# A change to a kernel

A Trainium2 kernel in raw Bass. Each change is traced through the code before it is run; then its result is given, and at the end why.

## The inputs

The reference program's inputs, by name, type and shape:

~~~text
x: float32 [32, 256, 256]
condB_t: float32 [32]
itok_B_34_63: int32 [32]
fside_Bx16xSxS_0: float32 [32, 16, 256, 256]
itok_B_0_7: int32 [32]
condB_dt: float32 [32]
mask_Bx1xSxS_bk0: bool [32, 1, 256, 256]
L0_cond_W1: float32 [128, 512]
L0_cond_b1: float32 [512]
L0_cond_W2: float32 [512, 512]
L0_cond_b2: float32 [512]
L0_cond_Wsc: float32 [512, 256]
L0_cond_bsc: float32 [256]
L0_cond_Wsh: float32 [512, 256]
L0_cond_bsh: float32 [256]
L0_cond_gamma: float32 [256, 256]
L0_cond_beta: float32 [256, 256]
L0_cond_W_in: float32 [256, 256]
L0_cond_b_in: float32 [256]
L0_cond_W_out: float32 [256, 256]
L0_cond_b_out: float32 [256]
L1_cond_W_ada: float32 [256, 512]
L1_cond_b_ada: float32 [512]
L1_cond_Wq: float32 [256, 256]
L1_cond_bq: float32 [256]
L1_cond_Wk: float32 [256, 256]
L1_cond_bk: float32 [256]
L1_cond_Wv: float32 [256, 256]
L1_cond_bv: float32 [256]
L1_cond_Wo: float32 [256, 256]
L1_cond_bo: float32 [256]
L1_cond_W1: float32 [256, 1024]
L1_cond_b1: float32 [1024]
L1_cond_W2: float32 [1024, 256]
L1_cond_b2: float32 [256]
L1_cond_g2: float32 [256]
L1_cond_beta2: float32 [256]
L2_cond_Wi: float32 [8, 256, 1024]
L2_cond_bi: float32 [8, 1024]
L2_cond_Wo: float32 [8, 1024, 256]
L2_cond_bo: float32 [8, 256]
L2_cond_gamma: float32 [8, 256]
L2_cond_beta: float32 [8, 256]
L3_cond_A_grid: float32 [2, 256, 256]
L3_cond_B_grid: float32 [3, 256, 256]
~~~

## The kernel

This version passes the check below. Parts that the changes do not touch are left out, as marked.

~~~python
import math
from contextlib import ExitStack
import concourse.bass as bass
import numpy as np
from concourse import mybir
BATCHES, SEQ, DIM, HEADS, FF, EXPERTS = 32, 256, 256, 16, 1024, 8
NOISE = 128
P = 128
HD = DIM // HEADS
CH = DIM // P
FC = FF // P
HEADS_PER_CHUNK = P // HD
HEADS_PER_GROUP = 4
GROUPS = HEADS // HEADS_PER_GROUP
RING = 3
BIAS_BUFFERS = 2
COEFS = K_MIXED, K_RIGHT, K_LEFT, K_ROW, K_MIDDLE, K_SECOND = range(6)
PARTS = 2
PV_LAG = 2
TWO_PI = 2.0 * math.pi
ROUND = 12582912.0
COND = 4 * CH
def stencil_matrices():
    first = np.zeros((SEQ, SEQ), np.float32)
    second = np.zeros((SEQ, SEQ), np.float32)
    for i in range(1, SEQ - 1):
        first[i, i - 1], first[i, i + 1] = -0.5, 0.5
        second[i, i - 1], second[i, i], second[i, i + 1] = 1.0, -2.0, 1.0
    first[0, :3] = (-1.5, 2.0, -0.5)
    first[-1, -3:] = (0.5, -2.0, 1.5)
    second[0, :4] = (2.0, -5.0, 4.0, -1.0)
    second[-1, -4:] = (-1.0, 4.0, -5.0, 2.0)
    return first, second
def build_program(nc, d, out):
    f32, f32r, i32, u8 = mybir.dt.float32, mybir.dt.float32r, mybir.dt.int32, mybir.dt.uint8
    ALU, ACT, AX = mybir.AluOpType, mybir.ActivationFunctionType, mybir.AxisListType
    PE_, DVE_ = nc.tensor, nc.vector
    ctx = ExitStack()
    with ctx:
        def sb(name, shape, dt=f32):
            return ctx.enter_context(nc.sbuf_tensor(name, [P] + shape, dt))
        def bank(name):
            return ctx.enter_context(nc.psum_tensor(name, [P, CH, DIM], f32))
        def sem(name):
            return ctx.enter_context(nc.semaphore(name))
        w_in, w_out = sb("w_in", [CH, DIM]), sb("w_out", [CH, DIM])
# ... lines 47 to 49 left out
        w_ff1, w_ff2 = sb("w_ff1", [CH, FF]), sb("w_ff2", [FC, DIM])
# ... lines 51 to 57 left out
        cols = sb("cols", [44])
# ... lines 59 to 61 left out
        cond_all, cond = sb("cond_all", [BATCHES, COND]), sb("cond", [COND])
        dt_all, dt = sb("dt_all", [BATCHES]), sb("dt", [1])
        expert = ctx.enter_context(nc.sbuf_tensor("expert", [1, BATCHES], i32))
        B_OUT, B_V, B_O, B_FF2 = range(4)
        C_BIN, C_BK, C_G2, C_BETA2, C_BQ, C_FF1 = 0, 2, 4, 6, 8, 10
        C_B1, C_B2, C_BSC, C_BSH, C_ADA = 18, 22, 26, 28, 30
        C_FREQ0, C_FREQ1, C_EVEN, C_ODD, C_PHASE = 34, 35, 36, 37, 38
        NEG_HALF = 0
        xT, mask_u8 = sb("xT", [CH, SEQ]), sb("mask_u8", [CH, SEQ], u8)
        bias = sb("bias", [BIAS_BUFFERS, HEADS_PER_GROUP, CH, SEQ])
        stat6, stat2, stat4 = sb("stat6", [CH, 6]), sb("stat2", [CH, 2]), sb("stat4", [4])
        varA, rstdA = sb("varA", [CH]), sb("rstdA", [CH])
        half_w, gate = sb("half_w", [CH, SEQ]), sb("gate", [CH, SEQ])
        h1 = sb("h1", [CH, SEQ])
# ... lines 76 to 78 left out
        x1T, x1T_kept_sb = sb("x1T", [CH, SEQ]), half_w
# ... lines 80 to 84 left out
        statB6, statB2 = sb("statB6", [CH, 6]), sb("statB2", [CH, 2])
        varB, rstdB = sb("varB", [CH]), sb("rstdB", [CH])
        x2_bias, xn2, hT = sb("x2_bias", [CH, DIM]), sb("xn2", [CH, DIM]), sb("hT", [CH, SEQ])
        hidden = sb("hidden", [FC, SEQ])
        x2, x3, x3_bias, x3T = gate, xn2, x2_bias, hT
        y = sb("y", [CH, DIM])
        f, field = y, x3
        q_parts, k_parts = sb("q_parts", [PARTS, CH, SEQ], f32r), sb("k_parts", [PARTS, CH, SEQ], f32r)
        prod = sb("prod", [3, CH, DIM])
        diff = sb("diff", [2, CH, DIM])
        edge = sb("edge", [2, CH, 2, 4])
        res = sb("res", [CH, DIM])
        S = [bank("S0"), bank("S1")]
        T = [bank("T0"), bank("T1")]
        C = bank("C")
        G = [bank("G0"), bank("G1")]
        F = bank("F")
# ... lines 102 to 111 left out
        t_i = ctx.enter_context(nc.sbuf_tensor("t_i", [P, BATCHES], i32))
# ... lines 113 to 125 left out
        with nc.Block() as block:
            @block.sync
            def _(sp):
                sp.dma_start(cols[:, :], d["cols"]).then_inc(cond_loaded, 16)
                sp.dma_start(t_f[:, 0, :], d["condB_t"].rearrange("(a n) -> a n", a=1).to_broadcast([P, BATCHES])).then_inc(cond_loaded, 16)
                sp.dma_start(t_i[:, :], d["itok_B_34_63"].rearrange("(a n) -> a n", a=1).to_broadcast([P, BATCHES])).then_inc(cond_loaded, 16)
                sp.dma_start(dt_all[:, :], d["condB_dt"].rearrange("(a n) -> a n", a=1).to_broadcast([P, BATCHES])).then_inc(cond_loaded, 16)
                sp.dma_start(s_w1, d["L0_cond_W1"]).then_inc(cond_loaded, 16)
                sp.dma_start(s_select, d["select"]).then_inc(select_loaded, 16)
                for dst, name in stage_loads:
                    sp.dma_start(dst, d[name].rearrange("(c p) n -> p c n", p=P)).then_inc(cond_loaded, 16)
                for a in range(2):
                    sp.dma_start(grids[:, a, :, :], d["L3_cond_A_grid"][a, :, :].rearrange("(c p) n -> p c n", p=P)).then_inc(cond_loaded, 16)
                for a in range(3):
                    sp.dma_start(grids[:, 2 + a, :, :], d["L3_cond_B_grid"][a, :, :].rearrange("(c p) n -> p c n", p=P)).then_inc(cond_loaded, 16)
                sp.dma_start(w_q[:, :, :], d["L1_cond_Wq"].rearrange("(c p) n -> p c n", p=P)).then_inc(w_q_loaded, 16)
                for dst, name in weight_loads:
                    sp.dma_start(dst[:, :, :], d[name].rearrange("(c p) n -> p c n", p=P)).then_inc(weights_loaded, 16)
                for a, name in enumerate(("L0_cond_b_out", "L1_cond_bv", "L1_cond_bo", "L1_cond_b2")):
                    sp.dma_start(rows[:, a, :], d[name].rearrange("(a n) -> a n", a=1).to_broadcast([P, DIM])).then_inc(weights_loaded, 16)
                sp.dma_start(expert[:, :], d["itok_B_0_7"].rearrange("(a n) -> a n", a=1)).then_inc(expert_loaded, 16)
                sp.wait_ge(expert_loaded, 16)
                sp.wait_ge(weights_loaded, 16 * (len(weight_loads) + 4))
            @block.gpsimd
            def _(pool):
                pool.memset(ident[:, :], 0.0).then_inc(ident_zeroed, 1)
                pool.memset(mean_w[:, :], 1.0 / P).then_inc(tables_made, 1)
                pool.memset(consts[:, 0:4], -0.5).then_inc(ex1_free, 1)
                pool.memset(consts[:, 4:8], -0.5).then_inc(ex2_free, 1)
                pool.memset(consts[:, 8:16], -0.5).then_inc(ex_small_free, 1)
                pool.memset(edge_coef[:, :, :, :, :], 0.0).then_inc(edges_cleared, 1)
                pool.memset(v_band[:, :, :].bitcast(f32), 0.0).then_inc(band_cleared, 1)
                pool.wait_ge(ident_zeroed, 1)
                pool.affine_select(out=ident[:, :], in_=ident[:, :], compare_op=ALU.not_equal, fill=1.0,
                                   base=0, pattern=[[-1, P]], channel_multiplier=1).then_inc(tables_made, 1)
            @block.vector
            def _(dve):
# ... lines 163 to 221 left out
                N = DIM
# ... lines 223 to 235 left out
            def _(act):
                act.wait_ge(angles_ready, 1)
                act.activation(emb[:, 0:3, :], ang[:, 12:15, :], ACT.Sin).then_inc(sines_ready, 1)
                act.wait_ge(select_loaded, 16)
                act.activation(select[:, :, :, :].rearrange("p a i n -> p (a i n)"), s_select, ACT.Copy)
                act.wait_ge(silu_half, 1)
                act.activation(emb[:, 5:7, :], emb[:, 3:5, :], ACT.Tanh).then_inc(silu_tanh, 1)
                act.wait_ge(silu_half, 2)
                act.activation(hid[:, 4:8, :], hid[:, 0:4, :], ACT.Tanh).then_inc(silu_tanh, 1)
            @block.tensor
            def _(pe):
                pe.wait_ge(cond_loaded, 16 * 14)
                pe.wait_ge(emb_ready, 1)
                for c in range(4):
                    last = pe.matmul(G[0][:, 0, c * BATCHES:(c + 1) * BATCHES], s_w1[:, c * P:(c + 1) * P], emb[:, 0, :], start=True, stop=True)
                last.then_inc(mlp_mm, 1)
                for c in range(4):
                    for k in range(2):
                        pe.matmul(F[:, 1, c * BATCHES:(c + 1) * BATCHES], s_ada[:, k, c * P:(c + 1) * P], emb[:, 1 + k, :], start=k == 0, stop=k == 1)
                pe.wait_ge(mlp_act, 1)
                for c in range(4):
                    for k in range(4):
                        last = pe.matmul(G[1][:, 0, c * BATCHES:(c + 1) * BATCHES], s_w2[:, k, c * P:(c + 1) * P], hid[:, 8 + k, :], start=k == 0, stop=k == 3)
                last.then_inc(mlp_mm, 1)
                pe.wait_ge(mlp_act, 2)
                for w, base in ((s_wsc, 0), (s_wsh, 2)):
                    for c in range(2):
                        for k in range(4):
                            last = pe.matmul(F[:, 0, (base + c) * BATCHES:(base + c + 1) * BATCHES], w[:, k, c * P:(c + 1) * P], hid[:, 12 + k, :], start=k == 0, stop=k == 3)
                last.then_inc(mlp_mm, 1)
        xT_loaded, x_loaded, mask_loaded = sem("xT_loaded"), sem("x_loaded"), sem("mask_loaded")
# ... lines 267 to 269 left out
        bias_free = [sem(f"bias_free{g}") for g in range(GROUPS)]
        stored = sem("stored")
        momentsA1_ready, momentsA2_ready, act1_ready, act2_ready, xn_ready, xn2_ready, x3_ready = (sem(n) for n in (
            "momentsA1_ready", "momentsA2_ready", "act1_ready", "act2_ready", "xn_ready", "xn2_ready", "x3_ready"))
        q_parts_ready, k_parts_ready, v_read, v_band_ready, k_stacked, probsT_ready, attnT_ready, expert_read = (sem(n) for n in (
            "q_parts_ready", "k_parts_ready", "v_read", "v_band_ready", "k_stacked", "probsT_ready", "attnT_ready", "expert_read"))
        probs_ready = sem("probs_ready")
        hT_ready, ff1_ready, x1T_ready, x3T_ready, q_stacked, ex_hidden_ready = (sem(n) for n in (
            "hT_ready", "ff1_ready", "x1T_ready", "x3T_ready", "q_stacked", "ex_hidden_ready"))
        stats1_done, stats2_done, proj_done, mm2_done, ff2_done, v_done = (sem(n) for n in (
            "stats1_done", "stats2_done", "proj_done", "mm2_done", "ff2_done", "v_done"))
        scores_done, k_select_done, attnT_done, ex2_done, stencil_done = (sem(n) for n in (
            "scores_done", "k_select_done", "attnT_done", "ex2_done", "stencil_done"))
        probsT_done, mm1_done, hT_done, ff1_done, x1T_done, x3T_done, qk_done, q_select_done, ex1_done = (sem(n) for n in (
            "probsT_done", "mm1_done", "hT_done", "ff1_done", "x1T_done", "x3T_done", "qk_done", "q_select_done", "ex1_done"))
# ... lines 285 to 288 left out
        varA_ready, rstdA_ready, varB_ready, rstdB_ready, varY_ready, rstdY_ready, x_bias_ready, x2_bias_ready = (sem(n) for n in (
            "varA_ready", "rstdA_ready", "varB_ready", "rstdB_ready", "varY_ready", "rstdY_ready", "x_bias_ready", "x2_bias_ready"))
        bias_masked, x3_for_bias, x3_bias_ready, y_ready, f_ready, edges_ready, terms_ready = (sem(n) for n in (
            "bias_masked", "x3_for_bias", "x3_bias_ready", "y_ready", "f_ready", "edges_ready", "terms_ready"))
        inner_ready, x1T_kept = sem("inner_ready"), sem("x1T_kept")
        AHEAD = 2
        LATER = HEADS - AHEAD
        def settle(eng, counts):
            for s, n in counts:
                eng.sem_inc(s, -n)
        def sync_body(sp, front, attention, tail):
            used = []
            def reuse(s):
                sp.wait_ge(s, 1)
                used.append(s)
            def chunked(src, b):
                return d[src][bass.ds(b, 1), :, :].rearrange("a (c p) n -> p (a c) n", p=P)
            def load_bias(b, g, free):
                if free is not None:
                    reuse(bias_free[free])
                src = d["fside"][bass.ds(b, 1), g, :, :].rearrange("a p (h c n) -> p (a h) c n", h=HEADS_PER_GROUP, c=CH)
                sp.dma_start(bias[:, g % BIAS_BUFFERS, :, :, :], src).then_inc(bias_loaded[g], 16)
            later = not (isinstance(front, int) and front == 0)
            if front is not None:
                if later:
                    reuse(xT_free)
                sp.dma_start(xT[:, :, :], chunked("xT", front)).then_inc(xT_loaded, 16)
                if later:
                    reuse(x_free)
# ... lines 318 to 344 left out
        def transposes(pe, dst, src):
            for c in range(CH):
                for r in range(CH):
                    last = pe.transpose(dst[:, c, r * P:(r + 1) * P], src[:, r, c * P:(c + 1) * P], ident[:, :])
            return last
        def feature_major(pe, dst, w, srcT):
            for c in range(CH):
                for k in range(CH):
                    last = pe.matmul(dst[:, c, :], w[:, k, c * P:(c + 1) * P], srcT[:, k, :], start=k == 0, stop=k == CH - 1)
            return last
        def row_major(pe, dst, srcT, w, r, chunks):
            for k in range(chunks):
                last = pe.matmul(dst[:, r, :], srcT[:, k, r * P:(r + 1) * P], w[:, k, :], start=k == 0, stop=k == chunks - 1)
            return last
        def tensor_body(pe, front, attention, tail):
            def hidden_layer(w, srcT, done, read, groups):
                for j in groups:
                    if j >= 2:
                        pe.wait_ge(read, j - 1)
                    for u in range(CH):
                        c = CH * j + u
                        for k in range(CH):
                            last = pe.matmul(G[(j + 1) % 2][:, u, :], w[:, k, c * P:(c + 1) * P], srcT[:, k, :], start=k == 0, stop=k == CH - 1)
                    last.then_inc(done, 1)
            def scores(h):
                part = P // 2 * (h % 2)
                for r in range(CH):
                    last = pe.matmul(S[h % 2][:, r, :], q_stack[part:part + P // 2, h // 2, r * P:(r + 1) * P],
                                     k_stack[part:part + P // 2, h // 2, :], start=True, stop=True)
                last.then_inc(scores_done, 1)
            def values(h):
                g, j = h // HEADS_PER_GROUP, h % HEADS_PER_GROUP
                pe.wait_ge(probsT_ready, h + 1)
                if j == 0 and g > 0:
                    pe.wait_ge(attnT_ready, g)
                at = P * h + 32 * (HEADS_PER_GROUP - 1 - j)
                for k in range(CH):
                    for part in (1, 0):
                        first, final = k == 0 and part == 1, k == CH - 1 and part == 0
                        last = pe.matmul(C[:, g % 2, :], v_band[:, k, at:at + P], probsT[:, part, h % RING, k, :],
                                         start=first and j == 0, stop=final and j == HEADS_PER_GROUP - 1)
                if j == HEADS_PER_GROUP - 1:
                    last.then_inc(attnT_done, 1)
            def stack(dst, parts, patterns, i):
                for c in range(CH):
                    for a in range(PARTS):
                        last = pe.matmul(dst[:, c, :], select[:, patterns[a], i, :], parts[:, a, c, :], start=a == 0, stop=a == 1)
                return last
            for h in range(HEADS):
                if h == HEADS - 2 and front:
                    settle(pe, [(s, 1) for s in (momentsA1_ready, act1_ready, momentsA2_ready, act2_ready, xn_ready, x1T_ready, q_parts_ready)])
                if h == HEADS - 2 and tail:
                    settle(pe, [(s, 1) for s in (xn2_ready, hT_ready, x3_ready, x3T_ready)] + ([(expert_read, 1)] if front else [])
                           + [(ff1_ready, 4), (ex1_loaded, 16), (ex2_loaded, 16), (ex_hidden_ready, 4)])
                if attention:
                    pe.wait_ge(probs_ready, h + 1)
                    transposes(pe, T[h % 2], probs[:, h % RING, :, :]).then_inc(probsT_done, 1)
                    if h + AHEAD < HEADS:
                        scores(h + AHEAD)
                    if h >= PV_LAG:
                        values(h - PV_LAG)
                if h == 0 and tail:
                    pe.wait_ge(xn2_ready, 1)
                    transposes(pe, G[0], xn2).then_inc(hT_done, 1)
                if h == 1 and front:
                    pe.wait_ge(momentsA1_ready, 1)
                    pe.matmul(F[:, 0, 0:2], mean_w[:, :], stat4[:, 0:2], start=True, stop=True).then_inc(stats1_done, 1)
                if h == 1 and tail:
                    pe.wait_ge(hT_ready, 1)
                    hidden_layer(w_ff1, hT, ff1_done, ff1_ready, (0, 1))
                if h == 2 and tail:
                    hidden_layer(w_ff1, hT, ff1_done, ff1_ready, (2, 3))
                if h == 3 and tail:
                    pe.wait_ge(ff1_ready, 4)
                    row_major(pe, G[1], hidden, w_ff2, 0, FC)
                if h == 4 and front:
                    pe.wait_ge(act1_ready, 1)
                    feature_major(pe, F, w_in, gate).then_inc(mm1_done, 1)
                if h == 5 and front:
                    pe.wait_ge(momentsA2_ready, 1)
                    pe.matmul(F[:, 0, 0:2], mean_w[:, :], stat4[:, 2:4], start=True, stop=True).then_inc(stats2_done, 1)
                if h == 5 and tail:
                    row_major(pe, G[1], hidden, w_ff2, 1, FC).then_inc(ff2_done, 1)
                if h == 6 and front:
                    pe.wait_ge(act2_ready, 1)
                    for r in range(CH):
                        last = row_major(pe, F, gate, w_out, r, CH)
                    last.then_inc(mm2_done, 1)
                if h == 6 and tail:
                    pe.wait_ge(x3_ready, 1)
                    transposes(pe, G[0], x3).then_inc(x3T_done, 1)
                if h == 7 and tail:
                    pe.wait_ge(x3T_ready, 1)
                    pe.wait_ge(ex1_loaded, 16)
                    hidden_layer(w_ex1, x3T, ex1_done, ex_hidden_ready, (0, 1))
                if h == 8 and tail:
                    hidden_layer(w_ex1, x3T, ex1_done, ex_hidden_ready, (2, 3))
                if h == 9 and tail:
                    pe.wait_ge(ex2_loaded, 16)
                    pe.wait_ge(ex_hidden_ready, 4)
                    row_major(pe, G[1], hidden, w_ex2, 0, FC)
                if h == 9 and front:
                    pe.wait_ge(xn_ready, 1)
                    transposes(pe, F, x0).then_inc(x1T_done, 1)
                if h == 10 and front:
                    pe.wait_ge(x1T_ready, 1)
                    feature_major(pe, F, w_q, x1T).then_inc(qk_done, 1)
                if h == 11 and tail:
                    row_major(pe, G[1], hidden, w_ex2, 1, FC).then_inc(ex2_done, 1)
                if h == 12 and front:
                    pe.wait_ge(q_parts_ready, 1)
# ... lines 456 to 458 left out
                if h == 13 and front:
                    if tail:
                        pe.wait_ge(expert_read, 1)
                    feature_major(pe, G[1], w_k, x1T).then_inc(qk_done, 1)
                if h >= HEADS - 2 and front:
                    stack(S[h % 2], q_parts, (0, 1), h % 2).then_inc(q_select_done, 1)
# ... lines 465 to 510 left out
        def v_places(r, part):
            lo = P - 32 + HD * part
            return v_band[:, r, :].rearrange("p (h x) -> p h x", x=P)[:, 0:HEADS, lo:lo + HD]
        def v_heads(src, r):
            return src[:, r, :].rearrange("p (h e) -> p h e", e=HD)
        def scalar_body(act, front, attention, tail):
            def affine(dst, src, scale, shift):
                for c in range(CH):
                    last = act.activation(dst[:, c, :], src[:, c, :], ACT.Identity,
                                          bias=shift[:, c:c + 1], scale=scale[:, c:c + 1] if scale is not None else 1.0)
                return last
            def softmax(h, k):
                for r in range(CH):
                    act.wait_ge(logits_ready, CH * k + r + 1)
                    p = probs[:, h % RING, r, :]
                    last = act.activation(p, p, ACT.Exp, scale=-1.0, bias=neg_max[:, h % 2, r, h:h + 1], accum_out=denom[:, r, h:h + 1])
                last.then_inc(exp_done, 1)
                if h % HEADS_PER_GROUP == HEADS_PER_GROUP - 1:
                    act.drain().then_inc(bias_free[h // HEADS_PER_GROUP], 1)
            def query_stack(i):
                act.wait_ge(q_select_done, i + 1)
                act.activation(q_stack[:, i::4, :], S[i % 2][:, :, :], ACT.Copy).then_inc(q_stacked, 1)
            def qk_high(parts, src, bias_cols, k):
                act.wait_ge(qk_done, k)
                affine(parts[:, 0, :, :], src, None, bias_cols).then_inc(qk_high_ready, 1)
            for h in range(HEADS):
                if h == HEADS - 2 and front:
                    settle(act, [(half_ready, 2), (mm1_done, 1), (x1T_done, 1), (qk_done, 2)] + ([(x1T_kept, 1)] if attention else []))
                if h == HEADS - 2 and tail is not None:
                    settle(act, [(hT_done, 1), (ff1_done, 4), (x3T_done, 1), (ex_cols_loaded, 16), (ex1_done, 4)])
                if attention:
                    act.wait_ge(probsT_done, h + 1)
                    act.activation(probsT[:, 0, h % RING, :, :], T[h % 2][:, :, :], ACT.Copy).then_inc(probsT_high_ready, 1)
                    if h + AHEAD < HEADS:
                        softmax(h + AHEAD, h)
                if h == 0 and tail is not None:
                    act.wait_ge(hT_done, 1)
                    affine(hT, G[0], cols[:, C_G2:C_G2 + CH], cols[:, C_BETA2:C_BETA2 + CH]).then_inc(hT_ready, 1)
                if h == 1 and tail is not None:
                    for j in range(4):
                        act.wait_ge(ff1_done, j + 1)
                        for u in range(CH):
                            c = CH * j + u
                            last = act.activation(hidden[:, c, :], G[(j + 1) % 2][:, u, :], ACT.Gelu_apprx_sigmoid, bias=cols[:, C_FF1 + c:C_FF1 + c + 1])
                        last.then_inc(ff1_ready, 1)
                if h == 2 and front:
                    act.wait_ge(half_ready, 1)
                    act.activation(gate[:, :, :], half_w[:, :, :], ACT.Tanh).then_inc(tanh_ready, 1)
                if h == 4 and front:
                    act.wait_ge(mm1_done, 1)
                    affine(h1, F, None, cols[:, C_BIN:C_BIN + CH]).then_inc(h1_ready, 1)
                if h == 5 and front:
                    act.wait_ge(half_ready, 2)
                    act.activation(gate[:, :, :], half_w[:, :, :], ACT.Tanh).then_inc(tanh_ready, 1)
                if h == 6 and tail is not None:
                    act.wait_ge(x3T_done, 1)
                    act.activation(x3T[:, :, :], G[0][:, :, :], ACT.Copy).then_inc(x3T_ready, 1)
                if h == 7 and tail is not None:
                    act.wait_ge(ex_cols_loaded, 16)
# ... lines 570 to 577 left out
                if h == 9 and front:
                    act.wait_ge(x1T_done, 1)
                    if attention:
                        act.wait_ge(x1T_kept, 1)
                    affine(x1T, F, cond[:, 4:4 + CH], cond[:, 6:6 + CH]).then_inc(x1T_ready, 1)
                    act.drain().then_inc(x_free, 1)
                if h == 10 and front:
# ... lines 585 to 598 left out
            if tail is not None:
                act.wait_ge(res_ready, 1)
                act.dma_start(out[bass.ds(tail, 1), :, :].rearrange("a (c p) n -> p (a c) n", p=P), res[:, :, :]).then_inc(stored, 16)
            heads = (LATER if attention else 0) + (AHEAD if front else 0)
            counts = [(logits_ready, CH * heads)] if front or attention else []
# ... lines 604 to 613 left out
        def vector_body(dve, front, attention, tail, first_store):
            def layer_moments(src, s6, s2, var, eps):
                for r in range(CH):
                    dve.bn_stats(out=s6[:, r, :], in_=src[:, r, :])
                dve.drain()
                for r in range(CH):
                    dve.bn_aggr(out=s2[:, r, :], in_=s6[:, r, :])
                dve.drain()
                return dve.tensor_scalar(var[:, :], s2[:, :, 1], eps, None, ALU.add)
            def normalise(dst, src, s2, rstd):
                for r in range(CH):
                    last = dve.tensor_scalar(dst[:, r, :], src[:, r, :], s2[:, r, 0:1], rstd[:, r:r + 1], ALU.subtract, ALU.mult)
                return last
            def partition_moments(src, k):
                dve.bn_stats(out=stat6[:, 0, :], in_=src[:, :, :].rearrange("p c n -> p (c n)"))
                dve.drain()
                dve.bn_aggr(out=stat2[:, 0, :], in_=stat6[:, 0, :])
                dve.drain()
                dve.tensor_copy(stat4[:, 2 * k:2 * k + 1], stat2[:, 0, 0:1])
                dve.scalar_tensor_tensor(out=stat4[:, 2 * k + 1:2 * k + 2], in0=stat2[:, 0, 0:1], scalar=stat2[:, 0, 0:1], in1=stat2[:, 0, 1:2],
                                         op0=ALU.mult, op1=ALU.add)
                return dve.drain()
            def global_variance():
                dve.tensor_copy(stat2[:, 1, :], F[:, 0, 0:2])
                dve.drain()
                dve.scalar_tensor_tensor(out=varA[:, 1:2], in0=stat2[:, 1, 0:1], scalar=stat2[:, 1, 0:1], in1=stat2[:, 1, 1:2],
                                         op0=ALU.mult, op1=ALU.subtract)
                dve.drain()
                return dve.tensor_scalar(varA[:, 0:1], varA[:, 1:2], -1.0, 1e-5, ALU.mult, ALU.add)
            def silu_argument(src, free):
                ins = dve.scalar_tensor_tensor(out=h1[:, :, :], in0=src[:, :, :], scalar=stat2[:, 1, 0:1], in1=gammaT[:, :, :],
                                               op0=ALU.subtract, op1=ALU.mult)
                if free is not None:
                    ins.then_inc(free, 1)
                dve.drain()
                dve.scalar_tensor_tensor(out=h1[:, :, :], in0=h1[:, :, :], scalar=rstdA[:, 0:1], in1=betaT[:, :, :], op0=ALU.mult, op1=ALU.add)
                dve.drain()
                for c in range(CH):
                    last = dve.tensor_scalar(half_w[:, c, :], h1[:, c, :], cond[:, c:c + 1], cond[:, 2 + c:3 + c], ALU.mult, ALU.add)
                return last
            def silu_product():
                return dve.scalar_tensor_tensor(out=gate[:, :, :], in0=gate[:, :, :], scalar=1.0, in1=half_w[:, :, :], op0=ALU.add, op1=ALU.mult)
            def logits(h, k):
                dve.wait_ge(scores_done, k + 1)
                dve.wait_ge(bias_masked, k + 1)
                for r in range(CH):
                    dve.tensor_tensor_reduce(out=probs[:, h % RING, r, :], in0=S[h % 2][:, r, :],
                                             in1=bias[:, h // HEADS_PER_GROUP % BIAS_BUFFERS, h % HEADS_PER_GROUP, r, :], scale=1.0, scalar=3.0e38,
                                             op0=ALU.add, op1=ALU.min, accum_out=neg_max[:, h % 2, r, h:h + 1]).then_inc(logits_ready, 1)
            def softmax_division(h, k):
                dve.wait_ge(exp_done, k + 1)
                dve.reciprocal(inv[:, :, h:h + 1], denom[:, :, h:h + 1])
                dve.drain()
                for r in range(CH):
                    p = probs[:, h % RING, r, :]
                    last = dve.tensor_scalar(p, p, inv[:, r, h:h + 1], None, ALU.mult)
                last.then_inc(probs_ready, 1)
            def group_output(g):
                dve.wait_ge(attnT_done, g + 1)
                dve.tensor_copy(attnT[:, g, :], C[:, g % 2, :]).then_inc(attnT_ready, 1)
            def qk_low(parts, src, bias_cols, k):
                dve.wait_ge(qk_high_ready, k)
                for c in range(CH):
                    last = dve.scalar_tensor_tensor(out=parts[:, 1, c, :], in0=src[:, c, :], scalar=bias_cols[:, c:c + 1], in1=parts[:, 0, c, :],
                                                    op0=ALU.add, op1=ALU.subtract)
                return last
            for h in range(HEADS):
# ... lines 681 to 689 left out
                    dve.tensor_tensor(out=probsT[:, 1, h % RING, :, :], in0=T[h % 2][:, :, :], in1=probsT[:, 0, h % RING, :, :], op=ALU.subtract)\
                        .then_inc(probsT_ready, 1)
                    if h + AHEAD < HEADS:
                        softmax_division(h + AHEAD, h)
                    if h % HEADS_PER_GROUP == PV_LAG - 1 and h >= HEADS_PER_GROUP:
                        group_output(h // HEADS_PER_GROUP - 1)
                if h == 1 and front is not None:
                    dve.wait_ge(stats1_done, 1)
                    global_variance().then_inc(varA_ready, 1)
                if h == 1 and front is not None:
                    dve.wait_ge(rstdA_ready, 1)
                    silu_argument(xT, xT_free).then_inc(half_ready, 1)
                if h == 2 and front is not None:
                    dve.wait_ge(tanh_ready, 1)
                    silu_product().then_inc(act1_ready, 1)
                if h == 4 and front is not None:
                    dve.wait_ge(h1_ready, 1)
                    partition_moments(h1, 1).then_inc(momentsA2_ready, 1)
                if h == 5 and front is not None:
                    dve.wait_ge(stats2_done, 1)
                    global_variance().then_inc(varA_ready, 1)
                    dve.wait_ge(rstdA_ready, 2)
                    silu_argument(h1, None).then_inc(half_ready, 1)
                    dve.wait_ge(tanh_ready, 2)
                    silu_product().then_inc(act2_ready, 1)
                if h == 5 and tail is not None:
                    dve.wait_ge(ff2_done, 1)
                    dve.wait_ge(x2_bias_ready, 1)
                    dve.tensor_tensor(out=x3[:, :, :], in0=G[1][:, :, :], in1=x2_bias[:, :, :], op=ALU.add).then_inc(x3_ready, 1)
                    dve.drain().then_inc(x3_for_bias, 1)
                if h == 6 and front is not None:
                    dve.wait_ge(mm2_done, 1)
                    dve.wait_ge(x_bias_ready, 1)
                    dve.tensor_tensor(out=x0[:, :, :], in0=F[:, :, :], in1=x_bias[:, :, :], op=ALU.add)
                    dve.drain()
                    layer_moments(x0, stat6, stat2, varA, 1e-5).then_inc(varA_ready, 1)
                if h == 7 and front is not None:
                    dve.wait_ge(rstdA_ready, 3)
                    normalise(x0, x0, stat2, rstdA).then_inc(xn_ready, 1)
                if h == 10 and front is not None:
                    qk_low(q_parts, F, q_cols, 1).then_inc(q_parts_ready, 1)
                if h == 11 and tail is not None:
                    dve.wait_ge(ex2_done, 1)
# ... lines 733 to 735 left out
                    if front is not None:
                        d_.then_inc(expert_read, 1)
                    layer_moments(y, statB6, statB2, varB, 1e-12).then_inc(varY_ready, 1)
                if h == 12 and tail is not None:
                    dve.wait_ge(rstdY_ready, 1)
                    normalise(y, y, statB2, rstdB).then_inc(y_ready, 1)
                if h == 12 and front is not None:
                    dve.wait_ge(v_done, 1)
                    dve.tensor_tensor(out=v[:, :, :], in0=F[:, :, :], in1=rows[:, B_V:B_V + 1, :].to_broadcast([P, CH, DIM]), op=ALU.add)\
                        .then_inc(v_read, 1)
                if h == 13 and front is not None:
                    qk_low(k_parts, G[1], cols[:, C_BK:C_BK + CH], 2).then_inc(k_parts_ready, 1)
                if h == 13 and tail is not None:
                    dve.wait_ge(f_ready, 1)
# ... lines 750 to 773 left out
            if attention:
                dve.wait_ge(proj_done, 1)
                dve.tensor_tensor(out=x2[:, :, :], in0=G[1][:, :, :], in1=rows[:, B_O:B_O + 1, :].to_broadcast([P, CH, DIM]), op=ALU.add)
                dve.drain()
                layer_moments(x2, statB6, statB2, varB, 1e-5).then_inc(varB_ready, 1)
                if front is not None:
                    dve.wait_ge(v_high_ready, 1)
                    for r in range(CH):
                        last = dve.tensor_tensor(out=v_places(r, 1), in0=v_heads(v, r), in1=v_places(r, 0), op=ALU.subtract)
                    last.then_inc(v_band_ready, 1)
            if tail is not None:
                dve.tensor_copy(dt[:, :], dt_all[:, bass.ds(tail, 1)])
                dve.drain()
                dve.wait_ge(terms_ready, 1)
                dve.scalar_tensor_tensor(out=field[:, :, :], in0=diff[:, 1, :, :], scalar=dt[:, 0:1], in1=f[:, :, :], op0=ALU.mult, op1=ALU.add)
                dve.drain()
                dve.wait_ge(stencil_done, 1)
                if not first_store:
                    dve.wait_ge(stored, 16)
                dve.scalar_tensor_tensor(out=res[:, :, :], in0=G[0][:, :, :], scalar=dt[:, 0:1], in1=field[:, :, :], op0=ALU.mult, op1=ALU.add)
                dve.drain()
                dve.tensor_scalar(res[:, :, :], res[:, :, :], 0.0, None, ALU.max).then_inc(res_ready, 1)
            if attention:
                dve.wait_ge(rstdB_ready, 1)
                normalise(xn2, x2, statB2, rstdB).then_inc(xn2_ready, 1)
            counts = [(s, (LATER if attention else 0) + (AHEAD if front is not None else 0)) for s in (scores_done, bias_masked, exp_done)] \
                if attention or front is not None else []
            if front is not None:
                counts += [(k_select_done, 4), (v_high_ready, 1)]
            if attention:
                counts += [(probsT_high_ready, HEADS), (attnT_done, GROUPS), (proj_done, 1), (rstdB_ready, 1)]
            if tail is not None:
                counts += [(terms_ready, 1), (stencil_done, 1)]
                if not first_store:
                    counts += [(stored, 16)]
            settle(dve, counts)
        def vector_iteration(dve, front, attention, tail, first_store):
            if front is not None:
                dve.tensor_copy(cond[:, :], cond_all[:, bass.ds(front, 1), :].rearrange("p a n -> p (a n)"))
                dve.wait_ge(xT_loaded, 16)
                dve.bn_stats(out=stat6[:, 0, :], in_=xT[:, :, :].rearrange("p c n -> p (c n)"))
                dve.drain()
                dve.bn_aggr(out=stat2[:, 0, :], in_=stat6[:, 0, :])
                dve.drain()
                dve.tensor_copy(stat4[:, 0:1], stat2[:, 0, 0:1])
                dve.scalar_tensor_tensor(out=stat4[:, 1:2], in0=stat2[:, 0, 0:1], scalar=stat2[:, 0, 0:1], in1=stat2[:, 0, 1:2],
                                         op0=ALU.mult, op1=ALU.add)
                dve.drain().then_inc(momentsA1_ready, 1)
            vector_body(dve, front, attention, tail, first_store)
        def pool_body(pool, front, attention, tail):
            def rsqrt(var, rstd, n):
                return pool.tensor_tensor(out=rstd[:, 0:n], in0=var[:, 0:n], in1=consts[:, NEG_HALF:NEG_HALF + n], op=ALU.pow)
            def mask_bias(heads):
                for h in heads:
                    if h % HEADS_PER_GROUP == 0:
                        pool.wait_ge(bias_loaded[h // HEADS_PER_GROUP], 16)
                    t = bias[:, h // HEADS_PER_GROUP % BIAS_BUFFERS, h % HEADS_PER_GROUP, :, :]
                    pool.tensor_tensor(out=t, in0=mask_far[:, :, :], in1=t, op=ALU.subtract).then_inc(bias_masked, 1)
            def product(slot, k):
                return pool.tensor_tensor(out=prod[:, slot, :, :], in0=coef[:, k, :, :], in1=f[:, :, :], op=ALU.mult)
            def add_row(dst, src, row):
                return pool.tensor_tensor(out=dst[:, :, :], in0=src[:, :, :], in1=row.to_broadcast([P, CH, DIM]), op=ALU.add)
            for h in range(HEADS):
# ... lines 837 to 839 left out
                if h == 1 and front:
                    pool.wait_ge(varA_ready, 1)
                    rsqrt(varA, rstdA, 1).then_inc(rstdA_ready, 1)
                if h == 3 and front:
                    pool.wait_ge(x_loaded, 16)
                    add_row(x_bias, x, rows[:, B_OUT:B_OUT + 1, :]).then_inc(x_bias_ready, 1)
                if h == 5 and front:
                    pool.wait_ge(varA_ready, 2)
                    rsqrt(varA, rstdA, 1).then_inc(rstdA_ready, 1)
                if h == 5 and tail:
                    pool.wait_ge(x3_for_bias, 1)
                    pool.wait_ge(ex_rows_loaded, 16)
                    add_row(x3_bias, x3, ex_rows[:, 0:1, :]).then_inc(x3_bias_ready, 1)
                if h == 6 and front:
                    pool.wait_ge(varA_ready, 3)
                    rsqrt(varA, rstdA, CH).then_inc(rstdA_ready, 1)
                if h == 7 and attention:
                    pool.tensor_copy(x1T_kept_sb[:, :, :], x1T[:, :, :]).then_inc(x1T_kept, 1)
                if h == 11 and front:
                    pool.wait_ge(mask_loaded, 16)
                    pool.drain()
                    pool.tensor_scalar(mask_far[:, :, :], mask_u8[:, :, :], 1.0e38, 1.0, ALU.mult, ALU.mult).then_inc(mask_free, 1)
                    pool.drain()
                if h == 11 and tail:
                    pool.wait_ge(varY_ready, 1)
                    rsqrt(varB, rstdB, CH).then_inc(rstdY_ready, 1)
                if h == 12 and tail:
                    pool.wait_ge(y_ready, 1)
# ... lines 868 to 892 left out
            if attention:
                pool.wait_ge(varB_ready, 1)
                rsqrt(varB, rstdB, CH).then_inc(rstdB_ready, 1)
                add_row(x2_bias, x2, rows[:, B_FF2:B_FF2 + 1, :]).then_inc(x2_bias_ready, 1)
            if front:
                mask_bias(range(2, HEADS_PER_GROUP))
# ... lines 899 to 905 left out
            settle(pool, counts)
        def program(eng, body, **first):
            body(eng, 0, None, None)
            body(eng, 1, 0, None)
            body(eng, 2, 1, 0, **first)
            with eng.Fori(2, BATCHES - 1) as i:
                body(eng, i + 1, i, i - 1)
            body(eng, None, BATCHES - 1, BATCHES - 2)
            body(eng, None, None, BATCHES - 1)
        def flags(body):
            return lambda eng, front, attention, tail: body(eng, front is not None, attention is not None, tail is not None)
        with nc.Block() as block:
            @block.sync
            def _(sp):
                program(sp, sync_body)
            @block.tensor
            def _(pe):
                program(pe, flags(tensor_body))
            @block.scalar
            def _(act):
                program(act, lambda eng, f_, a_, t_: scalar_body(eng, f_ is not None, a_ is not None, t_))
            @block.vector
            def _(dve):
                program(dve, lambda eng, f_, a_, t_, first_store=False: vector_iteration(eng, f_, a_ is not None, t_, first_store),
                        first_store=True)
                dve.wait_ge(stored, 16)
            @block.gpsimd
            def _(pool):
                program(pool, flags(pool_body))
def columns(v):
    return np.asarray(v).reshape(-1, P).T
def kernel(**inputs):
# ... lines 938 to 958 left out
    cols = np.concatenate([columns(g[n]) for n in (
        "L0_cond_b_in", "L1_cond_bk", "L1_cond_g2", "L1_cond_beta2", "L1_cond_bq", "L1_cond_b1", "L0_cond_b1", "L0_cond_b2",
        "L0_cond_bsc", "L0_cond_bsh", "L1_cond_b_ada")] + [tables], axis=1)
# ... lines 962 to 978 left out
    for n, a in arrays.items():
        a = np.ascontiguousarray(a)
        sent[f"in_{n}"] = a
        d[n] = nc.dram_tensor(f"in_{n}", a.shape, _mybir.dt.from_np(a.dtype), kind="ExternalInput").ap()
    out = nc.dram_tensor("out", (BATCHES, SEQ, DIM), _mybir.dt.float32, kind="ExternalOutput").ap()
# ... lines 984 to 987 left out
~~~

## The check

Each version is built for the chip and then run in the instruction-level simulator with its race detector on. The run must end, and the outputs must be finite and agree with the reference within bounds. A version can fail by a data race, a semaphore race, a deadlock, NaN or inf, wrong values, a read of memory that it has not written, or a refusal by the build. The simulator fills memory that was never written with NaN and refuses most reads of bytes that still belong to an earlier tile.

## Change 1, to the kernel above

~~~diff
--- before.py
+++ after.py
@@ -88,7 +88,7 @@
         hidden = sb("hidden", [FC, SEQ])
         x2, x3, x3_bias, x3T = gate, xn2, x2_bias, hT
         y = sb("y", [CH, DIM])
-        f, field = y, x3
+        f, field = y, h1
         q_parts, k_parts = sb("q_parts", [PARTS, CH, SEQ], f32r), sb("k_parts", [PARTS, CH, SEQ], f32r)
         prod = sb("prod", [3, CH, DIM])
         diff = sb("diff", [2, CH, DIM])
@@ -273,7 +273,7 @@
             "momentsA1_ready", "momentsA2_ready", "act1_ready", "act2_ready", "xn_ready", "xn2_ready", "x3_ready"))
         q_parts_ready, k_parts_ready, v_read, v_band_ready, k_stacked, probsT_ready, attnT_ready, expert_read = (sem(n) for n in (
             "q_parts_ready", "k_parts_ready", "v_read", "v_band_ready", "k_stacked", "probsT_ready", "attnT_ready", "expert_read"))
-        probs_ready = sem("probs_ready")
+        probs_ready, field_read = sem("probs_ready"), sem("field_read")
         hT_ready, ff1_ready, x1T_ready, x3T_ready, q_stacked, ex_hidden_ready = (sem(n) for n in (
             "hT_ready", "ff1_ready", "x1T_ready", "x3T_ready", "q_stacked", "ex_hidden_ready"))
         stats1_done, stats2_done, proj_done, mm2_done, ff2_done, v_done = (sem(n) for n in (
@@ -394,7 +394,7 @@
                 if h == HEADS - 2 and front:
                     settle(pe, [(s, 1) for s in (momentsA1_ready, act1_ready, momentsA2_ready, act2_ready, xn_ready, x1T_ready, q_parts_ready)])
                 if h == HEADS - 2 and tail:
-                    settle(pe, [(s, 1) for s in (xn2_ready, hT_ready, x3_ready, x3T_ready)] + ([(expert_read, 1)] if front else [])
+                    settle(pe, ([] if front else [(field_read, 1)]) + [(s, 1) for s in (xn2_ready, hT_ready, x3_ready, x3T_ready)] + ([(expert_read, 1)] if front else [])
                            + [(ff1_ready, 4), (ex1_loaded, 16), (ex2_loaded, 16), (ex_hidden_ready, 4)])
                 if attention:
                     pe.wait_ge(probs_ready, h + 1)
@@ -405,11 +405,13 @@
                         values(h - PV_LAG)
                 if h == 0 and tail:
                     pe.wait_ge(xn2_ready, 1)
-                    transposes(pe, G[0], xn2).then_inc(hT_done, 1)
+                    transposes(pe, G[1], xn2).then_inc(hT_done, 1)
                 if h == 1 and front:
                     pe.wait_ge(momentsA1_ready, 1)
                     pe.matmul(F[:, 0, 0:2], mean_w[:, :], stat4[:, 0:2], start=True, stop=True).then_inc(stats1_done, 1)
                 if h == 1 and tail:
+                    if not front:
+                        pe.wait_ge(field_read, 1)
                     pe.wait_ge(hT_ready, 1)
                     hidden_layer(w_ff1, hT, ff1_done, ff1_ready, (0, 1))
                 if h == 2 and tail:
@@ -420,16 +422,11 @@
                 if h == 4 and front:
                     pe.wait_ge(act1_ready, 1)
                     feature_major(pe, F, w_in, gate).then_inc(mm1_done, 1)
+                if h == 5 and tail:
+                    row_major(pe, G[1], hidden, w_ff2, 1, FC).then_inc(ff2_done, 1)
                 if h == 5 and front:
                     pe.wait_ge(momentsA2_ready, 1)
                     pe.matmul(F[:, 0, 0:2], mean_w[:, :], stat4[:, 2:4], start=True, stop=True).then_inc(stats2_done, 1)
-                if h == 5 and tail:
-                    row_major(pe, G[1], hidden, w_ff2, 1, FC).then_inc(ff2_done, 1)
-                if h == 6 and front:
-                    pe.wait_ge(act2_ready, 1)
-                    for r in range(CH):
-                        last = row_major(pe, F, gate, w_out, r, CH)
-                    last.then_inc(mm2_done, 1)
                 if h == 6 and tail:
                     pe.wait_ge(x3_ready, 1)
                     transposes(pe, G[0], x3).then_inc(x3T_done, 1)
@@ -437,6 +434,11 @@
                     pe.wait_ge(x3T_ready, 1)
                     pe.wait_ge(ex1_loaded, 16)
                     hidden_layer(w_ex1, x3T, ex1_done, ex_hidden_ready, (0, 1))
+                if h == 7 and front:
+                    pe.wait_ge(act2_ready, 1)
+                    for r in range(CH):
+                        last = row_major(pe, F, gate, w_out, r, CH)
+                    last.then_inc(mm2_done, 1)
                 if h == 8 and tail:
                     hidden_layer(w_ex1, x3T, ex1_done, ex_hidden_ready, (2, 3))
                 if h == 9 and tail:
@@ -541,11 +543,11 @@
                 if attention:
                     act.wait_ge(probsT_done, h + 1)
                     act.activation(probsT[:, 0, h % RING, :, :], T[h % 2][:, :, :], ACT.Copy).then_inc(probsT_high_ready, 1)
-                    if h + AHEAD < HEADS:
-                        softmax(h + AHEAD, h)
                 if h == 0 and tail is not None:
                     act.wait_ge(hT_done, 1)
-                    affine(hT, G[0], cols[:, C_G2:C_G2 + CH], cols[:, C_BETA2:C_BETA2 + CH]).then_inc(hT_ready, 1)
+                    affine(hT, G[1], cols[:, C_G2:C_G2 + CH], cols[:, C_BETA2:C_BETA2 + CH]).then_inc(hT_ready, 1)
+                if attention and h + AHEAD < HEADS:
+                    softmax(h + AHEAD, h)
                 if h == 1 and tail is not None:
                     for j in range(4):
                         act.wait_ge(ff1_done, j + 1)
@@ -693,6 +695,19 @@
                         softmax_division(h + AHEAD, h)
                     if h % HEADS_PER_GROUP == PV_LAG - 1 and h >= HEADS_PER_GROUP:
                         group_output(h // HEADS_PER_GROUP - 1)
+                if h == 1 and front is None:
+                    dve.drain().then_inc(field_read, 1)
+                if h == 1 and front is not None:
+                    dve.tensor_copy(cond[:, :], cond_all[:, bass.ds(front, 1), :].rearrange("p a n -> p (a n)"))
+                    dve.wait_ge(xT_loaded, 16)
+                    dve.bn_stats(out=stat6[:, 0, :], in_=xT[:, :, :].rearrange("p c n -> p (c n)"))
+                    dve.drain()
+                    dve.bn_aggr(out=stat2[:, 0, :], in_=stat6[:, 0, :])
+                    dve.drain()
+                    dve.tensor_copy(stat4[:, 0:1], stat2[:, 0, 0:1])
+                    dve.scalar_tensor_tensor(out=stat4[:, 1:2], in0=stat2[:, 0, 0:1], scalar=stat2[:, 0, 0:1], in1=stat2[:, 0, 1:2],
+                                             op0=ALU.mult, op1=ALU.add)
+                    dve.drain().then_inc(momentsA1_ready, 1)
                 if h == 1 and front is not None:
                     dve.wait_ge(stats1_done, 1)
                     global_variance().then_inc(varA_ready, 1)
@@ -705,6 +720,11 @@
                 if h == 4 and front is not None:
                     dve.wait_ge(h1_ready, 1)
                     partition_moments(h1, 1).then_inc(momentsA2_ready, 1)
+                if h == 5 and tail is not None:
+                    dve.wait_ge(ff2_done, 1)
+                    dve.wait_ge(x2_bias_ready, 1)
+                    dve.tensor_tensor(out=x3[:, :, :], in0=G[1][:, :, :], in1=x2_bias[:, :, :], op=ALU.add).then_inc(x3_ready, 1)
+                    dve.drain().then_inc(x3_for_bias, 1)
                 if h == 5 and front is not None:
                     dve.wait_ge(stats2_done, 1)
                     global_variance().then_inc(varA_ready, 1)
@@ -712,18 +732,13 @@
                     silu_argument(h1, None).then_inc(half_ready, 1)
                     dve.wait_ge(tanh_ready, 2)
                     silu_product().then_inc(act2_ready, 1)
-                if h == 5 and tail is not None:
-                    dve.wait_ge(ff2_done, 1)
-                    dve.wait_ge(x2_bias_ready, 1)
-                    dve.tensor_tensor(out=x3[:, :, :], in0=G[1][:, :, :], in1=x2_bias[:, :, :], op=ALU.add).then_inc(x3_ready, 1)
-                    dve.drain().then_inc(x3_for_bias, 1)
-                if h == 6 and front is not None:
+                if h == 7 and front is not None:
                     dve.wait_ge(mm2_done, 1)
                     dve.wait_ge(x_bias_ready, 1)
                     dve.tensor_tensor(out=x0[:, :, :], in0=F[:, :, :], in1=x_bias[:, :, :], op=ALU.add)
                     dve.drain()
                     layer_moments(x0, stat6, stat2, varA, 1e-5).then_inc(varA_ready, 1)
-                if h == 7 and front is not None:
+                if h == 8 and front is not None:
                     dve.wait_ge(rstdA_ready, 3)
                     normalise(x0, x0, stat2, rstdA).then_inc(xn_ready, 1)
                 if h == 10 and front is not None:
@@ -781,6 +796,9 @@
                     for r in range(CH):
                         last = dve.tensor_tensor(out=v_places(r, 1), in0=v_heads(v, r), in1=v_places(r, 0), op=ALU.subtract)
                     last.then_inc(v_band_ready, 1)
+            if attention:
+                dve.wait_ge(rstdB_ready, 1)
+                normalise(xn2, x2, statB2, rstdB).then_inc(xn2_ready, 1)
             if tail is not None:
                 dve.tensor_copy(dt[:, :], dt_all[:, bass.ds(tail, 1)])
                 dve.drain()
@@ -793,9 +811,6 @@
                 dve.scalar_tensor_tensor(out=res[:, :, :], in0=G[0][:, :, :], scalar=dt[:, 0:1], in1=field[:, :, :], op0=ALU.mult, op1=ALU.add)
                 dve.drain()
                 dve.tensor_scalar(res[:, :, :], res[:, :, :], 0.0, None, ALU.max).then_inc(res_ready, 1)
-            if attention:
-                dve.wait_ge(rstdB_ready, 1)
-                normalise(xn2, x2, statB2, rstdB).then_inc(xn2_ready, 1)
             counts = [(s, (LATER if attention else 0) + (AHEAD if front is not None else 0)) for s in (scores_done, bias_masked, exp_done)] \
                 if attention or front is not None else []
             if front is not None:
@@ -807,19 +822,6 @@
                 if not first_store:
                     counts += [(stored, 16)]
             settle(dve, counts)
-        def vector_iteration(dve, front, attention, tail, first_store):
-            if front is not None:
-                dve.tensor_copy(cond[:, :], cond_all[:, bass.ds(front, 1), :].rearrange("p a n -> p (a n)"))
-                dve.wait_ge(xT_loaded, 16)
-                dve.bn_stats(out=stat6[:, 0, :], in_=xT[:, :, :].rearrange("p c n -> p (c n)"))
-                dve.drain()
-                dve.bn_aggr(out=stat2[:, 0, :], in_=stat6[:, 0, :])
-                dve.drain()
-                dve.tensor_copy(stat4[:, 0:1], stat2[:, 0, 0:1])
-                dve.scalar_tensor_tensor(out=stat4[:, 1:2], in0=stat2[:, 0, 0:1], scalar=stat2[:, 0, 0:1], in1=stat2[:, 0, 1:2],
-                                         op0=ALU.mult, op1=ALU.add)
-                dve.drain().then_inc(momentsA1_ready, 1)
-            vector_body(dve, front, attention, tail, first_store)
         def pool_body(pool, front, attention, tail):
             def rsqrt(var, rstd, n):
                 return pool.tensor_tensor(out=rstd[:, 0:n], in0=var[:, 0:n], in1=consts[:, NEG_HALF:NEG_HALF + n], op=ALU.pow)
@@ -843,18 +845,18 @@
                 if h == 3 and front:
                     pool.wait_ge(x_loaded, 16)
                     add_row(x_bias, x, rows[:, B_OUT:B_OUT + 1, :]).then_inc(x_bias_ready, 1)
-                if h == 5 and front:
-                    pool.wait_ge(varA_ready, 2)
-                    rsqrt(varA, rstdA, 1).then_inc(rstdA_ready, 1)
                 if h == 5 and tail:
                     pool.wait_ge(x3_for_bias, 1)
                     pool.wait_ge(ex_rows_loaded, 16)
                     add_row(x3_bias, x3, ex_rows[:, 0:1, :]).then_inc(x3_bias_ready, 1)
-                if h == 6 and front:
+                if h == 5 and front:
+                    pool.wait_ge(varA_ready, 2)
+                    rsqrt(varA, rstdA, 1).then_inc(rstdA_ready, 1)
+                if h == 6 and attention:
+                    pool.tensor_copy(x1T_kept_sb[:, :, :], x1T[:, :, :]).then_inc(x1T_kept, 1)
+                if h == 7 and front:
                     pool.wait_ge(varA_ready, 3)
                     rsqrt(varA, rstdA, CH).then_inc(rstdA_ready, 1)
-                if h == 7 and attention:
-                    pool.tensor_copy(x1T_kept_sb[:, :, :], x1T[:, :, :]).then_inc(x1T_kept, 1)
                 if h == 11 and front:
                     pool.wait_ge(mask_loaded, 16)
                     pool.drain()
@@ -926,7 +928,7 @@
                 program(act, lambda eng, f_, a_, t_: scalar_body(eng, f_ is not None, a_ is not None, t_))
             @block.vector
             def _(dve):
-                program(dve, lambda eng, f_, a_, t_, first_store=False: vector_iteration(eng, f_, a_ is not None, t_, first_store),
+                program(dve, lambda eng, f_, a_, t_, first_store=False: vector_body(eng, f_, a_ is not None, t_, first_store),
                         first_store=True)
                 dve.wait_ge(stored, 16)
             @block.gpsimd
~~~

### Trace

1. Hunks in order.
- `field` moves from `x3` (= `xn2`) to `h1`.
- Semaphore `field_read` is new. PE settles 1 of it when there is a tail and no front.
- PE h == 0 transposes `xn2` into G[1] instead of G[0]. PE h == 1 waits on `field_read` when there is no front.
- PE h == 5 issues ff2 before stats2. The `w_out` product (F, `mm2_done`) moves from h == 6 to h == 7.
- ACT h == 0 reads G[1] for `hT`, now ahead of `softmax(2)`.
- DVE: the first-moment block (`cond`, `stat6`, `stat2`, `stat4`, `momentsA1_ready`) moves from the start of the iteration to h == 1. Without a front, a drain increments `field_read`.
- DVE h == 5: the x3 block precedes the second SiLU. The x0 block moves from 6 to 7, and its normalise from 7 to 8.
- DVE end: `normalise(xn2, ...)` precedes the `res` block.
- `vector_iteration` is removed and the program calls `vector_body`.
- Pool h == 5: `x3_bias` comes before the second rsqrt. The copy into `x1T_kept_sb` moves from h == 7 to h == 6, and the third rsqrt moves from 6 to 7, so the copy now precedes it.

2. `field` in h1. Tail writes: `dve.scalar_tensor_tensor(out=field[...], in0=diff[:, 1...], ..., in1=f...)`, and then `res` reads `field` with a drain between. Does another engine touch h1 then? ACT writes it at h == 4 (`affine(h1, F, ...)`) after `mm1_done`, which needs `act1_ready`, made by DVE at h == 2 of that iteration, behind the previous `res`. DVE consumed the value that ACT wrote there in the current iteration at h == 5, well before. The `silu_argument` write at h == 1 is on DVE's own queue, with drains after the field read. Shape [P, 2, 256] agrees. This closes at those lines for `h1` under its own name; its alias `v` is read by ACT and DVE after the head loop, and DVE's wait on `v_high_ready` and its drain before the field write order those reads.

3. xn2 early. `xn2` is also x3. As x3, its readers in the same iteration are PE's x3 transposes (`x3T_done`, h == 6) and the Pool's `x3_bias` at h == 5. Both feed the expert result, which DVE awaits with `ex2_done` at h == 11. The end-of-body `field` no longer lives there, so the `res` computation is not disturbed by it. `rstdB_ready` comes from the Pool after `varB_ready`, which DVE increments above the new wait. No printed wait in that Pool block depends on `res`.

4. G[1] for the xn2 transposes. DVE read G[1] for `x2` before `layer_moments`, and `xn2_ready` follows that through `dve.drain()`; PE waits for it at h == 0. ACT reads G[1] after `hT_done`, and `hidden_layer` j = 0 writes G[(0+1)%2] = G[1] after `hT_ready`. Closed.

5. G[0] with `res` unfinished. j = 1 writes G[0], which DVE may still be reading for the previous tail. With a front, PE at h == 1 first waits `momentsA1_ready`, now incremented by a DVE drain inside the h == 1 block, behind `res`. Without a front, it waits `field_read`, incremented by `dve.drain()`. That semaphore goes up once in each of the two final bodies (None, 31, 30) and (None, None, 31). Each has a tail, so each is settled by PE: 0→1→0 twice. Balanced. The unused combination cannot occur, since every body without a front has a tail.

6. First moments at h == 1. The removed block held `wait_ge(xT_loaded, 16)`, and the moved one keeps it. `cond` is overwritten after the preceding ACT h == 9 read. In a body with attention, DVE has passed waits for that iteration's q and k high parts, issued by ACT after it. In the first body there is no earlier reader. PE's stats1 wait is also h == 1, so no cycle: DVE's h == 0 and h == 1 attention work precedes its moments, and PE supplies that before waiting.

7. ACT order at h == 0: it waits `hT_done` before `softmax(2)`. PE reaches those transposes after `probs_ready` 1 and `scores(2)`, neither of which needs `softmax(2)`. `xn2_ready` was made in the previous body. No cycle.

8. The h == 5 to h == 8 reorder. PE ff2 needs `ff1_ready` 4, already awaited at h == 3. DVE awaits `ff2_done`, makes x3, then awaits `stats2_done`. The Pool awaits `x3_for_bias`, then `varA_ready` 2: same order as DVE. PE h == 6 awaits `x3_ready`, h == 7 awaits `act2_ready`; DVE h == 7 awaits `mm2_done`; the Pool h == 7 supplies `rstdA_ready` 3 for DVE h == 8; PE h == 9 awaits `xn_ready`. F goes stats2, w_out product, x0 read, x1T transposes, each behind a wait. No deadlock.

9. The kept copy. `x1T, x1T_kept_sb = sb("x1T", ...), half_w`: the copy's destination is `half_w`. Who else uses half_w at that time? DVE at h == 5: `silu_argument(h1, None)` writes `half_w[:, c, :]` for c = 0, 1; ACT's `activation(gate, half_w, ACT.Tanh)` at h == 5 reads it; `silu_product()` reads it again before `act2_ready`.

Old Pool order: h == 5 `wait_ge(varA_ready, 2)`; h == 6 `wait_ge(varA_ready, 3)`; h == 7 copy. Count 3 is made after x0, which needs `mm2_done`, which needs `act2_ready`. So the third count proved both half_w reads finished.

New order: h == 5 `varA_ready` 2, rsqrt incrementing `rstdA_ready` to 2; h == 6 `pool.tensor_copy(x1T_kept_sb, x1T)`; only h == 7 awaits count 3.

10. Run by hand in body(1, 0, None), the first with both front and attention. `varA_ready` = 2 lets the Pool through. `rstdA_ready` = 2 releases DVE, which runs two h1 passes with drains, then writes half_w. The Pool meanwhile goes to h == 6 and writes all of half_w, [P, 2, 256], with no wait on `half_ready`, `tanh_ready` or `act2_ready`. The two engines have separate instruction streams, and the Trainium skill's architecture overview says unsynced concurrent access to the same memory is a real hazard.

Do the left-out Pool lines 837 to 839 close it? They are unseen. The printed `mask_bias` waits only on `bias_loaded`, whose reuse depends on `bias_free`. For group 2 that is the ACT drain after `softmax(3)` at h == 1, before the second SiLU; nothing printed links it to `act2_ready`.

11. Does anything else order the copy's write against the SiLU? With a front, `x1T_kept` is awaited only by ACT at h == 9, which orders later work. DVE never waits for it before writing half_w. Both directions are open: Pool write against DVE write, against ACT's tanh read and against DVE's product read. The same holds in bodies (2, 1, 0) and all loop trips. If the values mixed, the gate or the kept residual would be wrong, but the race would be seen first.

12. Weighing: the G[0], `field`, `xn2` and semaphore-count changes close at printed waits. The fault is the Pool copy into half_w, hoisted above the `varA_ready` 3 wait that protected it. It is unordered on every schedule, beginning with the second body. Expected: a data race report on half_w, Pool against DVE or ACT.

Verdict before the run: it fails with a data race (chance of passing: 4 in 100).

### Result

The version failed with a data race.

~~~text
RaceCondition: Single-core race (core 0)
WRITE(half_w) without proper synchronization with prior op WRITE(half_w) which is Pool instruction #34, but this WRITE is only synchronized with Pool instructions through #32.
Prior Instruction I-4273 :  PL TensorCopy out=[dt.float32@half_w_set:[[512, 128], [1, 512]]] in=[dt.float32@x1T_set:[[512, 128], [1, 512]]]  update:S[x1T_kept]++1
Current Instruction I-3071 : DVE TensorScalarPtr out=[dt.float32@half_w_set:[[512, 128], [1, 256]]] in=[dt.float32@h1_set:[[512, 128], [1, 256]], dt.float32@cond_set:[[8, 128], [1, 1]], dt.float32@cond_set+2:[[8, 128], [1, 1]]] op0=AluOpType.mult reverse0=False op1=AluOpType.add reverse1=False apply_transpose=False is_tensor_scalar_addr=False is_scalar_tensor_tensor=False is_tensor_tensor_scan=False negate_second_output=False 
~~~

## Trying a fix

Steps 9 and 10 found it: I-4273, Pool #34, is the hoisted copy into `half_w`; I-3071 is DVE's SiLU write of chunk 0, synchronized only through Pool #32. The copy needs `varA_ready` 3 before it again, so it goes behind that wait at h == 7.

~~~diff
--- before.py
+++ after.py
@@ -853,9 +853,9 @@
                     pool.wait_ge(varA_ready, 2)
                     rsqrt(varA, rstdA, 1).then_inc(rstdA_ready, 1)
-                if h == 6 and attention:
-                    pool.tensor_copy(x1T_kept_sb[:, :, :], x1T[:, :, :]).then_inc(x1T_kept, 1)
                 if h == 7 and front:
                     pool.wait_ge(varA_ready, 3)
                     rsqrt(varA, rstdA, CH).then_inc(rstdA_ready, 1)
+                if h == 7 and attention:
+                    pool.tensor_copy(x1T_kept_sb[:, :, :], x1T[:, :, :]).then_inc(x1T_kept, 1)
                 if h == 11 and front:
                     pool.wait_ge(mask_loaded, 16)
~~~

`varA_ready` 3 follows x0, `mm2_done` and `act2_ready`, so both SiLU accesses of `half_w` precede the copy. `x1T_kept` still rises once per attention body, ahead of ACT's wait at h == 9, and the wait chain has no printed cycle. Bodies without a front never write `half_w` in a SiLU. The remaining risk is a second race that the first one hid, perhaps through a left-out alias of `x0` or a left-out reader of G[0] or G[1]. Chance of passing: 85 in 100.

The patched version passed the check.

The run confirms that, with the copy behind `varA_ready` 3, no second fault shows in the simulator; the patched version was not run on a chip. It cures the fault and gives up one part of the change, the copy ahead of the third rsqrt. The forecast's "both SiLU accesses of `half_w`" miscounts: the second SiLU has DVE's write, ACT's tanh read and DVE's product read. No single hunk was tested alone.

## Why change 1 failed

The deciding rule comes from the message and the code: when two engines touch the same bytes and at least one of them writes, a semaphore path has to order the two accesses. Before the change a wait meant for the variance of x0 also protected `half_w`. A chip can be harmed too: the Trainium skill's architecture overview says engines synchronise only through semaphores. A DVE write that lands after the Pool's spoils the kept x1T; a Pool write that lands between DVE's write and the last read of the second SiLU spoils the SiLU. Chip behaviour was not run.

The trace in hindsight. Steps 9 and 10 decided it: the alias, then the missing `varA_ready` 3. The message confirms the DVE and Pool writes as the pair; the collisions with ACT's tanh read and the product read are likely, not reported.

Step 3 is wrong to have both readers of x3 feed the product behind `ex2_done`. PE increments `ex2_done`, and the Pool's `x3_bias` read does not feed PE's product. `rstdB_ready`, which a later Pool instruction increments and DVE awaits before `normalise(xn2, ...)`, also orders that read before the new write of `xn2`.

The patched version keeps the new `field`, G[0], G[1] and `field_read` arrangements, so those closures stand in the simulator. Step 10 left the Pool lines 837 to 839 unseen, and the message shows that they do not order the pair.

To carry over. When a copy on one engine moves ahead of a wait, resolve the aliases of its destination and check whether that wait, meant for another value, was the only thing proving that the old readers and writers of those bytes were done.
